# A change to a kernel

A Trainium2 kernel in raw Bass. Each change is traced through the code before it is run; then its result is given, and at the end why.

## The inputs

The reference program's inputs, by name, type and shape:

~~~text
L0_attn_hidden_states: float32 [4, 1024, 256]
L0_attn_Wq: float32 [256, 256]
L0_attn_bq: float32 [256]
L0_attn_Wk: float32 [256, 256]
L0_attn_bk: float32 [256]
L0_attn_Wv: float32 [256, 256]
L0_attn_bv: float32 [256]
L0_attn_Wo: float32 [256, 256]
L0_attn_bo: float32 [256]
L0_attn_emb_rel_k: float32 [1, 9, 16]
L0_attn_emb_rel_v: float32 [1, 9, 16]
L0_ffn_gate_w: float32 [256, 8]
L0_ffn_gate_b: float32 [8]
L0_ffn_w1: float32 [8, 256, 1024]
L0_ffn_w3: float32 [8, 256, 1024]
L0_ffn_w2: float32 [8, 1024, 256]
~~~

## The kernel

This version passes the check below. Parts that the changes do not touch are left out, as marked.

~~~python
import concourse.bass as bass
from concourse import mybir
from contextlib import ExitStack
F32 = mybir.dt.float32
BF16 = mybir.dt.bfloat16
F16 = mybir.dt.float16
ALU = mybir.AluOpType
ACT = mybir.ActivationFunctionType
AX = mybir.AxisListType
P = 128
NB, L, E = 4, 1024, 256
H, D = 16, 16
T = NB * L
NT = T // P
TB = L // P
KC = E // P
CH = 512
NC = T // CH
CT = CH // P
W = 4
# ... lines 21 to 29 left out
SIDE = P // 2
# ... lines 31 to 38 left out
TS = 2 * P
XE = E + 4
NS = 2 * T // TS + X - 1
# ... lines 42 to 45 left out
ST = TS // P
# ... lines 47 to 51 left out
def scratch(nc):
    def dram(name, shape, dt):
        return nc.dram_tensor(name, shape, dt, kind="Internal").ap()
    return dict(
        xn=dram("xn_rows", [T + ST * P, E], F32),
# ... lines 57 to 61 left out
        slots=dram("slot_table", [NS * TS, 4], F32),
        moe=dram("expert_sums", [T + ST * P, E], F32),
    )
def held_over(nc, ctx, stacks):
    def sb(name, shape, dt=F32):
        return ctx.enter_context(nc.sbuf_tensor(name, shape, dt))
    def sem(name):
        return ctx.enter_context(nc.semaphore(name))
# ... lines 70 to 74 left out
    rows = sb("rows", [P, 2, CT, XE])
    spare_rows = rows[:, 1].rearrange("p i e -> p (i e)")
    tab = spare_rows[:, 0:4 * NS * ST].rearrange("p (n f) -> p n f", f=4)
    cols = [spare_rows[:, (4 + i) * NS * ST:(5 + i) * NS * ST] for i in range(3)]
    ws = big[:, 0:2 * KC * F].rearrange("p (m k f) -> p m k f", m=2, k=KC)
    return dict(
        wo=big[:, 2 * KC * F:].rearrange("p (k e) -> p k e", k=KC), bob=spare_rows[:, 7 * NS * ST:7 * NS * ST + E],
        rv=spare_rows[:, 7 * NS * ST + E:7 * NS * ST + E + D], c_in=sem("c_in"),
        tab=tab, token=cols[0].bitcast(mybir.dt.int32), mine=cols[1], gate=cols[2],
        tab_in=sems("tab_in"), token_ok=sem("token_ok"),
        w2s=w2s, area=area, w_in=sems("w_in"),
        kw=big[:].rearrange("p (u e) -> p u e", u=2), ws=ws, rows=rows,
        xr=rows[:, 0].rearrange("p (u i) e -> p u i e", u=2),
# ... lines 88 to 90 left out
        up=sb("up", [P, 2, NS]), down=sb("down", [P, 2, NS]),
# ... lines 92 to 100 left out
def stores_out(nc, ctx, held):
    def sem(name):
        return ctx.enter_context(nc.semaphore(name))
    return dict(
        part=[held["area"][:, i].bitcast(F16).rearrange("p (a t) -> p a t", a=2 * KC) for i in range(PARTS)],
        vrow=held["area"][:, 2].rearrange("p (i e) -> p i e", i=CT), rows=held["rows"],
        st_xn=sem("st_xn"), st_rows=sem("st_rows"), st_v=sem("st_v"), st_pad=sem("st_pad"),
        st_part=[sem(f"st_part{i}") for i in range(PARTS)])
def load_stack(eng, dr, stacks, g, u, row, came):
    for dst, src, parts in ((stacks["qs"], dr["sq"], Q_PARTS), (stacks["ks"], dr["sk"], K_PARTS)):
# ... lines 111 to 113 left out
def gather_rows(nc, dr, xr, token, came, s, u):
    for i in range(ST):
        nc.gpsimd.indirect_dma_start(
            out=xr[:, u, i, 0:E], out_offset=None, in_=dr["xn"],
            in_offset=bass.IndirectOffsetOnAxis(ap=token[:, s * ST + i:s * ST + i + 1], axis=0)).then_inc(came[u], 16)
def load_window(eng, dr, t, qw, kw, came):
    q_v = dr["q"].rearrange("(n p) e -> n p e", p=P)
    k_v = dr["k"][0:T, :].rearrange("(n p) e -> n p e", p=P)
    eng.dma_start(qw, q_v[t]).then_inc(came, 16)
    eng.dma_start(kw, bass.AP(k_v[t].tensor, k_v[t].offset, [[E, P], [1, NM * E]])).then_inc(came, 16)
def norm_and_project(nc, c, dr, x, Wq, bq, Wk, bk, Wv, bv, rel_k, gate_w, gate_b, band, logits, size, w1, w3, wsum, stacks, stores, held):
    with ExitStack() as ctx:
# ... lines 126 to 129 left out
        def sem(name):
            return ctx.enter_context(nc.semaphore("a_" + name))
# ... lines 132 to 157 left out
        qrow, krow = (stores["rows"][:, i, :, 0:E] for i in range(2))
# ... lines 159 to 180 left out
        with nc.Block() as block:
            @block.sync
            def _(sp):
# ... lines 184 to 186 left out
                for i, src in enumerate((bq, bk)):
                    sp.dma_start(bcol[:, i, :], src.rearrange("(k p) -> p k", p=P),
                                 allow_slow_non_contiguous=True).then_inc(w_in, 16)
                    sp.dma_start(brow[:, i, :], src.rearrange("(o e) -> o e", o=1).broadcast_to([P, E])).then_inc(w_in, 16)
                sp.dma_start(bvb[:], bv.rearrange("(o e) -> o e", o=1).broadcast_to([P, E])).then_inc(w_in, 16)
# ... lines 192 to 195 left out
                sp.dma_start(gb[:], gate_b.rearrange("(o e) -> o e", o=1).broadcast_to([P, X])).then_inc(w_in, 16)
                sp.wait_ge(const_ok, 1)
                for a in (dr["k"], dr["v"]):
                    for r in (0, W + T):
                        sp.dma_start(a[r:r + W, :], zpad[:]).then_inc(st_pad, 16)
                rows_xn = dr["xn"][0:T].rearrange("(n i p) e -> n p i e", p=P, i=CT)
# ... lines 202 to 206 left out
                def put_part(n, b, u, p):
                    sp.wait_ge(part_ok[p], n + 1)
                    for a, parts in enumerate((dr["sq"], dr["sk"])):
                        for k in range(KC):
                            rows = parts[p, b, 2 * k:2 * k + 2, :, :, u * CH:(u + 1) * CH].rearrange("g h d c -> (g h d) c")
                            sp.dma_start(rows, part[p][:, a * KC + k, :]).then_inc(st_part[p], 16)
                def chunk(n, u, b):
# ... lines 214 to 216 left out
                    sp.dma_start(rows_view(dr["v"], W)[n], vrow).then_inc(st_v, 16)
                    sp.wait_ge(krow_ok, n + 1)
                    sp.dma_start(rows_view(dr["q"])[n], qrow).then_inc(st_rows, 16)
                    sp.dma_start(rows_view(dr["k"], W)[n], krow).then_inc(st_rows, 16)
                    put_part(n, b, u, 1)
                    if n == NC - 2:
                        for p in range(PARTS):
                            sp.wait_ge(st_part[p], 16 * 2 * KC * 2)
                        load_stack(sp, dr, stacks, 0, 0, 0, stacks["in1"])
# ... lines 226 to 234 left out
            def _(pool):
# ... lines 236 to 249 left out
                nc.gpsimd.tensor_tensor(rk[:], relk[:].rearrange("p (m o) -> p m o", o=1).broadcast_to([P, NM, 8]),
                                        hmask[:].rearrange("p (o h) -> p o h", o=1).broadcast_to([P, NM, 8]),
                                        ALU.mult).then_inc(const_ok, 1)
            @block.vector
            def _(dve):
                def normed(n):
# ... lines 256 to 263 left out
                    nc.vector.tensor_tensor(mv[:, 0, :], st[:, :, 1], st[:, :, 4], ALU.add)
                    nc.vector.tensor_tensor(mv[:, 1, :], st[:, :, 1], st[:, :, 4], ALU.subtract)
                    link(nc.vector.tensor_tensor(mv[:, 2, :], st[:, :, 2], st[:, :, 5], ALU.add), 2)
                    nc.vector.tensor_scalar(mv[:, 0, :], mv[:, 0, :], 0.5, None, ALU.mult)
                    nc.vector.tensor_scalar(mv[:, 2, :], mv[:, 2, :], 1.0 / E, EPS, ALU.mult, ALU.add)
                    link(nc.vector.scalar_tensor_tensor(out=mv[:, 1, :], in0=mv[:, 1, :], scalar=0.25, in1=mv[:, 1, :],
                                                        op0=ALU.mult, op1=ALU.mult), 3)
                    nc.vector.tensor_tensor(std[:], mv[:, 1, :], mv[:, 2, :], ALU.add).then_inc(var_ok, 1)
# ... lines 272 to 279 left out
                def values(n):
                    dve.wait_ge(v_ok, n + 1)
                    after(dve, st_v, 16 * n)
                    for u in range(2):
                        src = pv[:, u, :].rearrange("p (i e) -> p i e", i=2)
                        b = bvb[:].rearrange("p (o e) -> p o e", o=1).broadcast_to([P, 2, E])
                        last = nc.vector.tensor_tensor(vrow[:, 2 * u:2 * u + 2, :], src, b, ALU.add)
                    last.then_inc(v_out, 1)
                def relative(n):
                    dve.wait_ge(rel_ok, n + 1)
                    for i in range(CT):
                        o = (i % 2) * RG
                        nc.vector.tensor_tensor(logits[:, n * CT + i, :], pv[:, i // 2, o + RELW:o + RG], gb[:], ALU.add)
                        src = pv[:, i // 2, o:o + RELW].rearrange("p (c m h) -> p c m h", c=2, m=NM)
                        for k in range(KC):
                            last = nc.vector.tensor_tensor(
                                band[:, n * CT + i, :, k * 8:(k + 1) * 8], src[:, k, :, :],
                                c["edge"][:, n * CT + i, :].rearrange("p (m o) -> p m o", o=1).broadcast_to([P, NM, 8]),
                                ALU.add)
                    last.then_inc(rel_out, 1)
                def chunk(n, u, b):
# ... lines 301 to 305 left out
                    for a in range(2):
                        rows = slice(a * KC, (a + 1) * KC)
                        last = nc.vector.scalar_tensor_tensor(out=part[1][:, rows, :], in0=qkT[:, rows, :], scalar=size[:, a:a + 1],
                                                              in1=part[0][:, rows, :], op0=ALU.mult, op1=ALU.subtract)
                    last.then_inc(part_ok[1], 1)
                    relative(n)
                def sizes():
                    steps = [0]
                    def then(ins):
                        steps[0] += 1
                        ins.then_inc(size_ok, 1)
                        dve.wait_ge(size_ok, steps[0])
                    dve.wait_ge(square_ok, 2)
                    dve.wait_ge(norm_ok, 1)
                    then(nc.vector.scalar_tensor_tensor(out=bound[:], in0=pv[:, 0, :].rearrange("p (a e) -> p a e", a=2),
                                                        scalar=float(E), in1=bound[:], op0=ALU.mult, op1=ALU.add))
# ... lines 322 to 324 left out
                    then(nc.vector.scalar_tensor_tensor(out=most[:, 3:4], in0=most[:, 1:2], scalar=2.0, in1=most[:, 2:3],
                                                        op0=ALU.mult, op1=ALU.add))
# ... lines 327 to 334 left out
                    nc.vector.tensor_scalar(size[:, 2:3], size[:, 2:3], float(D) ** -0.5, None, ALU.mult).then_inc(most_ok, 1)
# ... lines 336 to 340 left out
            def _(act):
# ... lines 342 to 349 left out
                def chunk(n, u, b):
# ... lines 351 to 363 left out
                    for a in range(2):
                        rows = slice(a * KC, (a + 1) * KC)
                        last = nc.scalar.activation(part[0][:, rows, :], qkT[:, rows, :], ACT.Copy, scale=size[:, a:a + 1])
# ... lines 367 to 460 left out
class Route:
    def __init__(self, nc, ctx, logits, dst, meta, spare, table, iota_e, slot_expert):
        def sb(name, shape, dt=F32):
            return ctx.enter_context(nc.sbuf_tensor("r_" + name, shape, dt))
        def sem(name):
            return ctx.enter_context(nc.semaphore("r_" + name))
        I32 = mybir.dt.int32
        self.nc, self.logits, self.dst, self.meta, self.spare = nc, logits, dst, meta, spare
        self.table, self.iota_e, self.slot_expert = table, iota_e, slot_expert
        self.iota_k = sb("iota_k", [P, T // TS])
        self.iota_s = sb("iota_s", [P, NS])
        self.iota_i = sb("iota_i", [P, NS], I32)
# ... lines 473 to 478 left out
        self.first = sb("first", [P, 2, NT])
# ... lines 480 to 486 left out
        self.over = sb("over", [P, X, T // TS])
        self.slots = sb("slots", [P, X])
# ... lines 489 to 492 left out
        self.where = sb("where", [P, 2, NT])
        self.past = sb("past", [P, NS, X])
# ... lines 495 to 498 left out
    def constants(self, pool):
        nc = self.nc
        count = [0]
        def then(ins):
            count[0] += 1
            ins.then_inc(self.made, 1)
            pool.wait_ge(self.made, count[0])
        then(nc.gpsimd.iota(self.iota_i[:], [[1, NS]], base=0, channel_multiplier=0))
        then(nc.gpsimd.memset(self.tri[:], 1.0))
        then(nc.gpsimd.memset(self.ones[:], 1.0))
        then(nc.gpsimd.affine_select(out=self.tri[:], in_=self.tri[:], compare_op=ALU.is_gt, fill=0.0, base=0,
                                     pattern=[[1, P]], channel_multiplier=-1))
# ... lines 511 to 514 left out
        then(nc.gpsimd.tensor_copy(self.spare[:], self.iota_t[:, NT:NT + 1]))
# ... lines 516 to 527 left out
    def choose(self, dve):
        nc = self.nc
        iota_e, first, hot, rest, scan, ends = self.iota_e, self.first, self.hot, self.rest, self.scan, self.ends
        place, meta, eg, m, slot_expert = self.place, self.meta, self.eg, self.m, self.slot_expert
        def then(ins):
            self.steps += 1
            ins.then_inc(self.chain, 1)
            dve.wait_ge(self.chain, self.steps)
        def over_x(a):
            return a.rearrange("p (n o) -> p n o", o=1).broadcast_to([P, NT, X])
        def over_n(a):
            return a.rearrange("p (o e) -> p o e", o=1).broadcast_to([P, NT, X])
        dve.wait_ge(self.made, self.CONST)
        then(nc.vector.tensor_scalar(self.iota_k[:], self.iota_i[:, 0:T // TS], float(TS), None, ALU.mult))
        for k, src in ((0, self.logits), (1, rest)):
            then(nc.vector.tensor_reduce(m[:, k, :], src[:], AX.X, ALU.max))
            then(nc.vector.tensor_tensor(self.eq, src[:], over_x(m[:, k, :]), ALU.is_equal))
            then(nc.vector.scalar_tensor_tensor(out=self.cand, in0=self.eq, scalar=-float(X), in1=over_n(iota_e[:]),
                                                op0=ALU.mult, op1=ALU.add))
            then(nc.vector.tensor_reduce(first[:, k, :], self.cand, AX.X, ALU.min))
            then(nc.vector.tensor_scalar_add(first[:, k, :], first[:, k, :], float(X)))
            then(nc.vector.tensor_tensor(hot[:, k], over_n(iota_e[:]), over_x(first[:, k, :]), ALU.is_equal))
            if k == 0:
                then(nc.vector.scalar_tensor_tensor(out=rest[:], in0=hot[:, 0], scalar=FAR, in1=self.logits[:],
                                                    op0=ALU.mult, op1=ALU.add))
        nc.vector.tensor_tensor(self.chosen[:], hot[:, 0], hot[:, 1], ALU.add).then_inc(self.chosen_ok, 1)
        nc.vector.tensor_tensor(self.gap[:], m[:, 1, :], m[:, 0, :], ALU.subtract).then_inc(self.gap_ok, 1)
    def settle(self, dve):
        nc = self.nc
        iota_e, first, hot, rest, scan, ends = self.iota_e, self.first, self.hot, self.rest, self.scan, self.ends
        place, meta, eg, m, slot_expert = self.place, self.meta, self.eg, self.m, self.slot_expert
        def then(ins):
            self.steps += 1
            ins.then_inc(self.chain, 1)
        def over_x(a):
            return a.rearrange("p (n o) -> p n o", o=1).broadcast_to([P, NT, X])
        def over_n(a):
            return a.rearrange("p (o e) -> p o e", o=1).broadcast_to([P, NT, X])
        KMAX = T // TS
        dve.wait_ge(self.eg_ok, 1)
        then(nc.vector.tensor_scalar_add(self.sg[:], eg[:], 1.0))
        yield
        then(nc.vector.tensor_copy(meta[:, :, 3], first[:, 0, :]))
        yield
        then(nc.vector.reciprocal(rest[:, :, 0], self.sg[:]))
        yield
        then(nc.vector.tensor_tensor(meta[:, :, 1], eg[:], rest[:, :, 0], ALU.mult))
        yield
        then(nc.vector.tensor_tensor(meta[:, :, 2], rest[:, :, 0], meta[:, :, 1], ALU.subtract))
        yield
        dve.wait_ge(self.count_ok, 1)
        total = self.counts[:, 1]
        then(nc.vector.tensor_copy(scan[:, 0], total))
        yield
        a, step = 0, 1
        while step < NT:
            then(nc.vector.tensor_copy(scan[:, 1 - a, 0:step, :], scan[:, a, 0:step, :]))
            yield
            then(nc.vector.tensor_tensor(scan[:, 1 - a, step:, :], scan[:, a, step:, :], scan[:, a, 0:NT - step, :], ALU.add))
            yield
            a, step = 1 - a, 2 * step
        then(nc.vector.tensor_tensor(self.over[:], scan[:, a, NT - 1, :].rearrange("p (e o) -> p e o", o=1).broadcast_to([P, X, KMAX]),
                                     self.iota_k[:].rearrange("p (o k) -> p o k", o=1).broadcast_to([P, X, KMAX]), ALU.is_gt))
        yield
        then(nc.vector.tensor_reduce(self.slots[:], self.over[:], AX.X, ALU.add))
        yield
        then(nc.vector.tensor_copy(ends[:, 0, :], self.slots[:]))
        yield
        b, step = 0, 1
        while step < X:
            then(nc.vector.tensor_copy(ends[:, 1 - b, 0:step], ends[:, b, 0:step]))
            yield
            then(nc.vector.tensor_tensor(ends[:, 1 - b, step:], ends[:, b, step:], ends[:, b, 0:X - step], ALU.add))
            yield
            b, step = 1 - b, 2 * step
        then(nc.vector.tensor_tensor(self.start[:], ends[:, b, :], self.slots[:], ALU.subtract))
        yield
        then(nc.vector.tensor_scalar(self.start[:], self.start[:], float(TS), None, ALU.mult))
        yield
        then(nc.vector.tensor_tensor(place[:], scan[:, a], total, ALU.subtract))
        yield
        then(nc.vector.tensor_tensor(place[:], place[:], self.counts[:, 0], ALU.add))
        yield
        then(nc.vector.tensor_tensor(place[:], place[:], over_n(self.start[:]), ALU.add))
        yield
        for k in range(2):
            then(nc.vector.tensor_tensor(self.pick[:, k], hot[:, k], place[:], ALU.mult))
            yield
            then(nc.vector.tensor_reduce(self.where[:, k, :], self.pick[:, k], AX.X, ALU.add))
            yield
        then(nc.vector.tensor_tensor(self.past[:], self.iota_s[:].rearrange("p (s o) -> p s o", o=1).broadcast_to([P, NS, X]),
                                     ends[:, b, :].rearrange("p (o e) -> p o e", o=1).broadcast_to([P, NS, X]), ALU.is_ge))
        yield
        then(nc.vector.tensor_reduce(slot_expert[:], self.past[:], AX.X, ALU.add))
        yield
        then(nc.vector.tensor_scalar_min(slot_expert[:], slot_expert[:], float(X - 1)))
# ... lines 624 to 629 stand in the diff
    X1 = TB * HG
    FOLDS = 4
    MLEAD = 9
    AHEAD = 46
    LEADS = [AHEAD - XS] + [min(12 + 2 * (g - 1), 20) for g in range(1, NG)]
    TURN0, TURN1 = 22, 59
    HALF = X1 // 2
    FIRST_ROWS = 2 * MROWS * HG
    COUNT_AT, SETTLE_AT = 1, 2
    NEAR_AT, BATCH = 4, 3
    B1, B2, BP = 2, 3, 4
    SUMS = 5
    SPREAD_AT = 26
    N_SUMS = -(-(NT + ST) // SUMS)
    with ExitStack() as ctx:
        def sb(name, shape, dt=F32):
            return ctx.enter_context(nc.sbuf_tensor("t_" + name, shape, dt))
        def ps(name, shape, dt=F32):
            return ctx.enter_context(nc.psum_tensor("t_" + name, shape, dt))
        def sem(name):
            return ctx.enter_context(nc.semaphore("t_" + name))
        def sems(name):
            return [sem(f"{name}{i}") for i in range(2)]
        qs, ks, in1, in2 = stacks["qs"], stacks["ks"], stacks["in1"], stacks["in2"]
        lows, highs = slice(0, ROWS), slice(SIDE, STACK + ROWS)
        vx = sb("vx", [P, 2, TB, HG * VW])
        vv = held["area"][:, 0].rearrange("p (u i v) -> p u i v", u=2, v=HG * D)
        pr = sb("pr", [P, BP, HG, CH])
        mx = sb("mx", [P, HG, TB])
        seen = held["area"][:, 3].bitcast(BF16).rearrange("p (u l) -> p u l", u=2)
        mparts = sb("mparts", [P, 4, HG, TB], F16)
        mt = sb("mt", [2 * HG * TB, P], F16)
        ot = sb("ot", [P, CH])
        zero = sb("zero", [P, ST, XE])
        tab, token, tab_in, token_ok = (held[n] for n in ("tab", "token", "tab_in", "token_ok"))
        CHUNK = 8 * ST
        qw = stores["vrow"][:, 0:2, :]
# ... lines 667 to 673 stand in the diff
        s1 = ps("s1", [P, B1, L])
        s2 = ps("s2", [P, B2, CH])
        po = ps("po", [P, CH])
        vin, pad_ok, vx_ok = sems("vin"), sem("pad_ok"), sem("vx_ok")
        zeros_ok = sem("zeros_ok")
        s1_ok, mx_ok, chain, mparts_ok, mt_ps_ok, mt_ok, m_in = (
            sem("s1_ok"), sem("mx_ok"), sem("chain"), sem("mparts_ok"), sem("mt_ps_ok"), sem("mt_ok"), sem("m_in"))
        s2_ok, exp_ok, pv_ok, ot_ok, otT_ok, oa_ok = (
            sem("s2_ok"), sem("exp_ok"), sem("pv_ok"), sem("ot_ok"), sem("otT_ok"), sem("oa_ok"))
        N_STACK = 2 * ROWS // D
        ws, wh, wl, xr, xh, xl, up, down = (held[n] for n in ("ws", "wh", "wl", "xr", "xh", "xl", "up", "down"))
        x_in, ws_in, xt_ps, xt_ok, xl_ok, wh_ok, wl_ok = (
            held[n] for n in ("x_in", "ws_in", "xt_ps", "xt_ok", "xl_ok", "wh_ok", "wl_ok"))
        w2s, w_in = held["w2s"], held["w_in"]
        ones = sb("ones", [2 * X, P])
        diag = sb("diag", [2 * X, 2 * X])
        wmax = sb("wmax", [2 * X, 1])
        bound = sb("bound", [P, 2, X])
        slot_is = sb("slot_is", [P, NS, X])
        picked = sb("picked", [P, NS, X])
        slot_bound = sb("slot_bound", [P, 2, NS])
        ones_ok, wt_ok, wb_ok, setup, up_ok, near_ok = (
            sem("ones_ok"), sem("wt_ok"), sem("wb_ok"), sem("setup"), sem("up_ok"), sem("near_ok"))
        W_TURN, B_TURN, X_TURN = 6, 14, 24
        vd = dr["v"][W:W + T, :].rearrange("(b i p) (g v) -> b g p i v", p=P, i=TB, v=HG * D)
        def turn(u, n):
            return (u * XS + n) % B2
        def freed(g, u, n):
            return g * XS + n - 2 + (1 if u == 0 and n < 2 else 0)
        def value_turn(k):
            half, i = k // TB, k % TB
            return half * TB * HG + max(3 * i + 11, HG * (i + 1) + 2)
        def first_passed(g, n):
            if g == 0 and n < TURN0:
                return XS + LEADS[0] + -(-(2 - LEADS[0]) * (n + 1) // TURN0)
            if g == 0:
                return XS + 2 + min(-(-XS * (n + 1 - TURN0) // (TURN1 - TURN0)),
                                    XS + max(0, -(-(LEADS[1] - 2) * (n + 1 - TURN1) // (XS - TURN1))))
            more = LEADS[min(g + 1, NG - 1)]
            return min(NG * XS, XS * (g + 1) + LEADS[g] + -(-(XS + more - LEADS[g]) * (n + 1) // XS))
        def rows_turn(g):
            return XS - MLEAD if g else TURN1
        def rows_tile(g, half=1):
            if g == 0:
                return (first_passed(0, TURN0) + 1) // 2
            return (first_passed(g - 1, rows_turn(g - 1)) + 1) // 2
        def tile_of(n):
            return n // CT % HG, n // HALF * CT + n % CT
        def far_pieces(tile, half):
            pieces = []
            for r in range(2):
                first = tile * P + r * SIDE - W
                a, b = max(first, half * CH), min(first + SIDE + 2 * W, half * CH + CH)
                if a < b:
                    pieces.append((r, a - half * CH, b - a, a - (tile * P - W)))
            return pieces
        route = Route(nc, ctx, logits, dst, meta, spare, table, iota_e, slot_expert)
        with nc.Block() as block:
            @block.sync
            def _(sp):
                def load1(g, u):
                    load_stack(sp, dr, stacks, g, u, 0, in1)
                def load_values(b, gg, u):
                    sp.dma_start(vv[:, u], vd[b, gg]).then_inc(vin[u], 16)
                def load2(g, b, gg, u):
                    load_values(b, gg, u)
                    load_stack(sp, dr, stacks, g, u, STACK, in2)
                def half_maximum(u, half):
                    sp.wait_ge(mt_ok, half + 1)
                    for j in range(MROWS):
                        for h in range(HG):
                            row = (j * HG + h) * TB + half * CT
                            sp.dma_start(qs[SIDE + j:SIDE + j + 1, u, h, half * CH:(half + 1) * CH].rearrange("o (i t) -> o i t", t=P),
                                         mt[row:row + CT, :]).then_inc(m_in, 16)
                def maximum(g, u):
                    sp.wait_ge(mt_ok, g + 2)
# ... lines 750 to 756 stand in the diff
                for p in range(PARTS):
                    sp.wait_ge(stores["st_part"][p], 16 * 2 * KC * NC)
                load_values(0, 0, 0)
                half_maximum(0, 0)
                load2(1, 0, 1, 1)
                def step(g, b2, g2, u, more1=True, more2=True):
                    maximum(g + 1, 1 - u)
                    if more1:
                        sp.wait_ge(s1_ok, X1 * (g + 2))
                        load1(g + 3, 1 - u)
                    if more2:
                        sp.wait_ge(pv_ok, 2 * TB * (g + 1))
                        load2(g + 2, b2, g2, u)
                sp.wait_ge(s1_ok, X1)
                load1(2, 0)
# ... lines 772 to 779 stand in the diff
                for r in range(NB - 2):
                    for v in range(4):
                        step(4 * r + 2 + v, r + 1, v, v % 2)
                        piece = slice((4 * r + v) * SUMS, min((4 * r + v + 1) * SUMS, NT + ST))
                        if piece.start < NT + ST:
                            sp.dma_start(sums[:, piece], zero[:, 0:1, 0:E].broadcast_to(
                                [P, piece.stop - piece.start, E])).then_inc(sums_out, 16)
                step(10, 3, 0, 0)
                step(11, 3, 1, 1)
                step(12, 3, 2, 0)
                step(13, 3, 3, 1, more1=False)
                step(14, 0, 0, 0, more1=False, more2=False)
                sp.wait_ge(sums_out, 16 * N_SUMS)
                def expert(s):
                    return sp.value_load(table[0:1, s:s + 1], min_val=0, max_val=X - 1)
                def load_split(s, m):
                    sp.dma_start(ws[:, m], (w1, w3)[m][expert(s)].rearrange("(k p) f -> p k f", p=P)).then_inc(ws_in[m], 16)
                def load_second(s):
                    sp.dma_start(w2s[:, s], w2[expert(s)].rearrange("(k p) f -> p k f", p=P)).then_inc(w_in[s], 16)
                sp.wait_ge(band_ok, NT)
# ... lines 800 to 806 stand in the diff
                sp.wait_ge(vx_ok, NG)
                load_second(0)
                load_second(1)
                c_in, rv = held["c_in"], held["rv"]
                sp.dma_start(held["wo"], Wo.rearrange("(k p) e -> p k e", p=P)).then_inc(c_in, 16)
                sp.dma_start(held["bob"], bo.rearrange("(o e) -> o e", o=1).broadcast_to([P, E])).then_inc(c_in, 16)
                for m in range(NM):
                    r = m * (H // 2)
                    sp.dma_start(rv[r:r + H // 2, :], rel_v[0, m:m + 1, :].broadcast_to([H // 2, D])).then_inc(c_in, 16)
                for m in range(2):
                    sp.wait_ge(wl_ok, NPC * (m + 1))
                    load_split(1, m)
            @block.gpsimd
            def _(pool):
                nc.gpsimd.memset(vx[:], 0.0).then_inc(pad_ok, 1)
                pool.wait_ge(pad_ok, 1)
                nc.gpsimd.memset(vx[:].rearrange("p u i (h v) -> p (u i h) v", v=VW)[:, :, D:D + 1], 1.0).then_inc(pad_ok, 1)
                route.constants(pool)
                nc.gpsimd.memset(zero[:], 0.0).then_inc(zero_ok, 1)
                pool.wait_ge(zero_ok, 1)
                nc.gpsimd.tensor_copy(zero[:, 0, E:E + 1], spare[:])
                nc.gpsimd.tensor_scalar(zero[:, 1, E:E + 1], spare[:], float(P), None, ALU.add).then_inc(zero_ok, 1)
                def products(t, u, k):
                    pool.wait_ge(win_in[u], 32 * (k + 1))
                    held = kw[:, u, :].rearrange("p (m e) -> p m e", m=NM)
                    nc.gpsimd.tensor_tensor(held, held, qw[:, u:u + 1, :].broadcast_to([P, NM, E]), ALU.mult).then_inc(mul_ok, 1)
                def fold(t, u):
                    terms = kw[:, u, :].rearrange("p (q d) -> p q d", d=D)
                    pool.wait_ge(mul_ok, t + 1)
                    for f in range(FOLDS):
                        w = D >> (f + 1)
                        if f < FOLDS - 1:
                            nc.gpsimd.tensor_tensor(terms[:, :, 0:w], terms[:, :, 0:w], terms[:, :, w:2 * w],
                                                    ALU.add).then_inc(fold_ok, 1)
                            pool.wait_ge(fold_ok, (FOLDS - 1) * t + f + 1)
                        else:
                            nc.gpsimd.tensor_tensor(dot[:, u, :].rearrange("p (q o) -> p q o", o=1), terms[:, :, 0:w],
                                                    terms[:, :, w:2 * w], ALU.add).then_inc(sum_ok, 1)
                    pool.wait_ge(sum_ok, t + 1)
                def add_to_band(t, u):
                    scores = band[:, t, :, :].rearrange("p m h -> p (m h)")
                    nc.gpsimd.tensor_tensor(scores, scores, dot[:, u, :], ALU.add).then_inc(band_ok, 1)
# ... lines 849 to 860 stand in the diff
                pool.wait_ge(route.dst_ok, 1)
                for t in range(NT):
                    if t % BATCH == 0:
                        pool.wait_ge(mparts_ok, NEAR_AT + 2 + t // BATCH)
                    products(t, t % 2, t // 2)
                    fold(t, t % 2)
                    if t < NT - 2:
                        load_window(pool, dr, t + 2, qw[:, t % 2, :], kw[:, t % 2, :], win_in[t % 2])
                    add_to_band(t, t % 2)
                    if t % BATCH == BATCH - 1 or t == NT - 1:
                        for r in range(t // BATCH * BATCH, t + 1):
                            send(r)
                for i, part in enumerate((slice(0, CHUNK), slice(CHUNK, NS * ST))):
                    pool.wait_ge(tab_in[i], 16)
                    nc.gpsimd.tensor_copy(token[:, part], tab[:, part, 0]).then_inc(token_ok, 1)
                    pool.wait_ge(token_ok, i + 1)
                    if i == 0:
                        for n in range(2):
                            gather_rows(nc, dr, xr, token, x_in, n, n)
                nc.gpsimd.memset(ones[:], 1.0).then_inc(ones_ok, 1)
                pool.wait_ge(up_ok, 1)
                pool.wait_ge(pv_ok, 2 * TB * (NG - 1))
                for n in range(2 * NPC):
                    m, k, cols = n // NPC, n % NPC // 2, slice(n % 2 * (F // 2), (n % 2 + 1) * (F // 2))
                    pool.wait_ge(ws_in[m], 16)
                    nc.gpsimd.tensor_scalar(wh[:, 0, m, k, cols], ws[:, m, k, cols], up[:, m, 0:1], None, ALU.mult).then_inc(wh_ok, 1)
            @block.tensor
            def _(pe):
                def pass1(at):
                    tile, half = at // 2, at % 2
                    g, u, buf = tile // X1, tile // X1 % 2, tile % B1
                    h, i = tile_of(tile % X1)
                    if half == 0:
                        if tile % X1 == 0:
                            pe.wait_ge(in1[u], 16 * N_STACK * (g // 2 + 1))
                        for behind in (g - 1, g):
                            if behind >= 0 and tile == rows_tile(behind):
                                pe.wait_ge(mt_ok, behind + 2)
                        after(pe, mx_ok, tile - B1 + 1)
                    last = nc.tensor.matmul(s1[:, buf, half * CH:(half + 1) * CH], qs[lows, u, h, i * P:(i + 1) * P],
                                            ks[lows, u, h, half * CH:(half + 1) * CH], start=True, stop=True, tile_position=(0, 0))
                    if half == 1:
                        last.then_inc(s1_ok, 1)
                def pass2(g, u, n):
                    half, i, h, bank = n // (TB * HG), n // HG % TB, n % HG, turn(u, n)
                    after(pe, exp_ok, freed(g, u, n))
                    far = far_pieces(i, half)
                    last = nc.tensor.matmul(s2[:, bank, :], ks[highs, u, h, i * P:(i + 1) * P],
                                            qs[highs, u, h, half * CH:(half + 1) * CH],
                                            start=True, stop=not far, tile_position=(SIDE, 0))
                    for x, (r, a, m, j) in enumerate(far):
                        last = nc.tensor.matmul(s2[:, bank, a:a + m], c["eye"][SIDE:P, r, :], c["far"][SIDE:P, r, j:j + m],
                                                start=False, stop=(x == len(far) - 1), tile_position=(SIDE, 0))
                    last.then_inc(s2_ok, 1)
                def values(g, u, k, part):
                    half, i = k // TB, k % TB
                    cols = slice(part * (CH // 2), (part + 1) * (CH // 2))
                    if part == 0:
                        pe.wait_ge(exp_ok, g * XS + HG * (k + 1))
                        if i == 0:
                            after(pe, oa_ok, 2 * g + half)
                    for h in range(HG):
                        last = nc.tensor.matmul(po[h * VW:(h + 1) * VW, cols], vx[:, u, i, h * VW:(h + 1) * VW],
# ... lines 924 to 946 left out
                def first_slot(n):
# ... lines 948 to 956 left out
                    if n == X_TURN:
                        pe.wait_ge(x_in[0], 16 * ST)
                        for j in range(KC):
                            for i in range(ST):
# ... lines 961 to 1005 left out
            def _(dve):
# ... lines 1007 to 1009 left out
                def maxima(b, v):
                    g, u = NG // NB * b + v, v % 2
                    def parts(s, before):
# ... lines 1013 to 1018 left out
                        nc.vector.tensor_tensor(neg_v[:, b, v, :, s], mparts[:, 0, :, s], mparts[:, 1, :, s], ALU.add).then_inc(mparts_ok, 1)
                    for n in range(X1):
# ... lines 1021 to 1023 left out
                        nc.vector.tensor_tensor_reduce(
                            out=seen[:, buf, :], in0=s1[:, buf, :], in1=c["hide"][:, (TB - 1 - row) * P:(TB - 1 - row) * P + L],
                            scale=1.0, scalar=LOW, op0=ALU.add, op1=ALU.max, accum_out=mx[:, h, row:row + 1]).then_inc(mx_ok, 1)
# ... lines 1027 to 1046 left out
                def then(ins):
                    steps[0] += 1
                    ins.then_inc(tail_ok, 1)
                    dve.wait_ge(tail_ok, steps[0])
                def set_up():
                    done = [0]
                    def then(ins):
                        done[0] += 1
                        ins.then_inc(setup, 1)
                        dve.wait_ge(setup, done[0])
# ... lines 1057 to 1059 left out
                    then(nc.vector.tensor_tensor(slot_is[:], iota_e[:].rearrange("p (o e) -> p o e", o=1).broadcast_to([P, NS, X]),
                                                 slot_expert[:].rearrange("p (s o) -> p s o", o=1).broadcast_to([P, NS, X]),
# ... lines 1062 to 1064 left out
                    for m in range(2):
                        then(nc.vector.tensor_tensor(picked[:], slot_is[:],
                                                     bound[:, m:m + 1, :].broadcast_to([P, NS, X]), ALU.mult))
                        then(nc.vector.tensor_reduce(slot_bound[:, m, :], picked[:], AX.X, ALU.add))
# ... lines 1069 to 1072 left out
                def take_share(tiles, heads):
                    rows = oa[:, tiles, heads, :]
                    share = neg[:, tiles, heads].rearrange("p n (h o) -> p n h o", o=1)
                    nc.vector.tensor_tensor(rows, rows, share.broadcast_to(list(rows.shape)), ALU.mult)
# ... lines 1077 to 1084 left out
                nc.vector.tensor_tensor(band[:], band[:], bmax[:].rearrange("p n (o h) -> p n o h", o=1).broadcast_to(
                    [P, NT, NM, H]), ALU.add).then_inc(near_ok, 1)
# ... lines 1087 to 1178 left out
def finish_and_experts(nc, c, dr, held, x, Wo, bo, rel_v, band, oa, w1, w3, w2, table, slot_expert, out):
    with ExitStack() as ctx:
# ... lines 1181 to 1184 left out
        def sem(name):
            return ctx.enter_context(nc.semaphore("e_" + name))
# ... lines 1187 to 1192 left out
        tab, token, mine, gate, tab_in, token_ok = (held[n] for n in ("tab", "token", "mine", "gate", "tab_in", "token_ok"))
        sg = sb("sg", [P, 2, TS])
        hT = sb("hT", [P, FC, TS])
        y = sb("y", [P, 2, ST, E])
        px = ps("px", [P, KC, TS])
        pa = ps("pa", [P, PA, 2, TS])
        py = ps("py", [P, ST, CH])
# ... lines 1200 to 1206 left out
        R = NM * HH
# ... lines 1208 to 1224 left out
        on = sb("on", [P, 2, E])
# ... lines 1226 to 1237 left out
        sums_v, out_v = (a.rearrange("(n p i) e -> n p (i e)", p=P, i=CT) for a in (dr["moe"][0:T, :], out))
        def windows(n):
            v = dr["v"][0:T, :].rearrange("(n p) e -> n p e", p=P)[n]
            return bass.AP(v.tensor, v.offset, [[E, P], [1, NM * E]])
        def slots(eng, body):
            for s in range(NS):
# ... lines 1244 to 1250 left out
        with nc.Block() as block:
            @block.sync
            def _(sp):
# ... lines 1254 to 1260 left out
                def slot(s, u, k, tiles=True):
                    if not isinstance(s, int) or 0 < s < NS - 1:
                        sp.wait_ge(y_ps, s)
                        load(s + 1, 1 - u)
                    if not isinstance(s, int) or s < NS - 2:
                        load_split(s + 2, 0)
                        load_split(s + 2, 1)
                slots(sp, slot)
                sp.wait_ge(r_out, 16 * NT)
                sp.wait_ge(y_out[0], 32 * ((NS + 1) // 2))
                sp.wait_ge(y_out[1], 32 * (NS // 2))
# ... lines 1272 to 1275 left out
            def _(pool):
                def put(s, u, k):
# ... lines 1278 to 1281 left out
                    for i in range(ST):
                        nc.gpsimd.indirect_dma_start(
                            out=dr["moe"], out_offset=bass.IndirectOffsetOnAxis(ap=token[:, s * ST + i:s * ST + i + 1], axis=0),
                            in_=y[:, u, i, :], in_offset=None, compute_op=ALU.add).then_inc(y_out[u], 16)
                def add_rows(t, u, k):
                    pool.wait_ge(res_ok, t + 1)
                    pool.wait_ge(y_out[u], 32 * (k + 1))
                    nc.gpsimd.indirect_dma_start(
                        out=dr["moe"], out_offset=bass.IndirectOffsetOnAxis(ap=rows_at[:, t:t + 1], axis=0),
                        in_=res[:, u, :], in_offset=None, compute_op=ALU.add).then_inc(r_out, 16)
# ... lines 1292 to 1294 left out
                def products(t, u, k):
                    pool.wait_ge(v_in[u], 32 * (k + 1))
                    after(pool, res_ok, t - 1)
                    nc.gpsimd.tensor_tensor(xb[:, u, :], xt[:, u, :], bob, ALU.add)
                    after(pool, on_ok, t - 1)
                    for k in range(2):
                        cols = slice(k * P, (k + 1) * P)
                        nc.gpsimd.tensor_tensor(
                            prod[:, u, :, cols].rearrange("p m (h d) -> p m h d", d=D),
                            vs[:, u, :, cols].rearrange("p m (h d) -> p m h d", d=D),
                            e[:, u, k * R:(k + 1) * R].rearrange("p (m h o) -> p m h o", h=HH, o=1).broadcast_to([P, NM, HH, D]),
# ... lines 1306 to 1309 left out
                def slot(s, u, k, tiles=True):
                    tiles = tiles and not (isinstance(s, int) and s >= TSLOTS)
                    if 0 < s < NS - 1:
                        pool.wait_ge(xt_ps, s)
                        gather_rows(nc, dr, xr, token, x_in, s + 1, 1 - u)
# ... lines 1315 to 1330 left out
                for s in range(NS):
                    slot(s, s % 2, s // 2, tiles=s < TSLOTS)
                put(NS - 1, (NS - 1) % 2, (NS - 1) // 2)
                pool.wait_ge(y_out[0], 32 * ((NS + 1) // 2))
                pool.wait_ge(y_out[1], 32 * (NS // 2))
            @block.tensor
            def _(pe):
                def columns(s, u, k):
                    pe.wait_ge(x_in[u], 16 * ST * (k + 1))
                    after(pe, xl_ok, s)
                    for j in range(KC):
                        for i in range(ST):
# ... lines 1343 to 1353 left out
                def outputs(s, u, f):
# ... lines 1355 to 1357 left out
                    for i in range(ST):
# ... lines 1359 to 1391 left out
                def slot(s, u, k, tiles=True):
                    first, final = isinstance(s, int) and s == 0, isinstance(s, int) and s == NS - 1
                    pe.wait_ge(xl_ok, s + 1)
                    pe.wait_ge(wl_ok, 2 * NPC * (s + 1))
                    for f in range(FC):
# ... lines 1397 to 1401 left out
                        elif not first:
# ... lines 1403 to 1410 left out
                slots(pe, slot)
            @block.scalar
            def _(act):
# ... lines 1414 to 1423 left out
                def keep_outputs(s, u, k):
# ... lines 1425 to 1427 left out
                    for i in range(ST):
                        last = nc.scalar.activation(y[:, u, i], py[:, i, 0:E], ACT.Copy, scale=gate[:, s * ST + i:s * ST + i + 1])
# ... lines 1430 to 1440 left out
                def slot(s, u, k, tiles=True):
                    first, final = isinstance(s, int) and s == 0, isinstance(s, int) and s == NS - 1
                    for f in range(FC):
# ... lines 1444 to 1452 left out
                        if f == LAG - 1 and not first:
# ... lines 1454 to 1459 left out
                slots(act, slot)
            @block.vector
            def _(dve):
# ... lines 1463 to 1467 left out
                def totals(t, j):
                    dve.wait_ge(e_ok, t + 1)
                    link(nc.vector.tensor_reduce(es[:].rearrange("p (k h) -> p k h", k=2), e[:, j, :].rearrange("p (k m h) -> p k h m", k=2, h=HH),
                                             AX.X, ALU.add))
                    linked(t, 1)
                    link(nc.vector.tensor_tensor(z[:], es[:], oa[:, t, :, D], ALU.add))
                    linked(t, 2)
                    link(nc.vector.reciprocal(rz[:], z[:]))
                def window_sum(t, j, part):
                    dve.wait_ge(prod_ok, 2 * t + part + 1)
                    cols = slice(part * P, (part + 1) * P)
                    link(nc.vector.tensor_reduce(o1[:, cols], prod[:, j, :, cols].rearrange("p m e -> p e m"), AX.X, ALU.add))
                def rows(t, j):
                    linked(t, 5)
                    link(nc.vector.tensor_tensor(o2[:].rearrange("p (h d) -> p h d", d=D), o1[:].rearrange("p (h d) -> p h d", d=D),
                                                 oa[:, t, :, 0:D], ALU.add))
# ... lines 1484 to 1486 left out
                    link(nc.vector.tensor_tensor(o3[:], o2[:], prow[:, 0, :], ALU.add))
                    linked(t, 7)
                    after(dve, on_ps_ok, t - 1)
                    nc.vector.tensor_tensor(on[:, j, :].rearrange("p (h d) -> p h d", d=D),
                                            o3[:].rearrange("p (h d) -> p h d", d=D),
                                            rz[:].rearrange("p (h o) -> p h o", o=1).broadcast_to([P, H, D]),
                                            ALU.mult).then_inc(on_ok, 1)
                def result(t, j):
                    dve.wait_ge(att_ok, t + 1)
                    after(dve, r_out, 16 * (t - 1))
                    nc.vector.tensor_tensor(res[:, j, :], prow[:, 1, :], xb[:, j, :], ALU.add).then_inc(res_ok, 1)
# ... lines 1498 to 1507 left out
                def gates():
                    for i in range(2):
                        dve.wait_ge(tab_in[i], 16)
                    nc.vector.tensor_tensor(
                        mine.rearrange("p (s i) -> p s i", i=ST), tab[:, :, 3].rearrange("p (s i) -> p s i", i=ST),
                        slot_expert[:].rearrange("p (s o) -> p s o", o=1).broadcast_to([P, NS, ST]), ALU.is_equal).then_inc(row_ok, 1)
                    dve.wait_ge(row_ok, 1)
                    nc.vector.tensor_tensor(mine, mine, tab[:, :, 2], ALU.mult).then_inc(row_ok, 1)
                    dve.wait_ge(row_ok, 2)
                    nc.vector.tensor_tensor(gate, mine, tab[:, :, 1], ALU.add).then_inc(gate_ok, 1)
                def relative_rows():
                    dve.wait_ge(set_ok, 2)
                    nc.vector.tensor_reduce(hsel[:], pick[:], AX.X, ALU.add).then_inc(rvm_ok, 1)
                    dve.wait_ge(rvm_ok, 1)
                    dve.wait_ge(c_in, 16 * (2 + NM))
                    last = nc.vector.tensor_tensor(
                        rvm[:], rv[0:R, :].rearrange("p (o d) -> p o d", o=1).broadcast_to([R, HH, D]),
                        hsel[0:R, :].rearrange("p (h o) -> p h o", o=1).broadcast_to([R, HH, D]), ALU.mult)
                    last.then_inc(rvm_ok, 1)
                def slot(s, u, k, tiles=True):
                    first, final = isinstance(s, int) and s == 0, isinstance(s, int) and s == NS - 1
                    for f in range(FC):
                        if f == 2 and first:
                            gates()
                        if f == 4 and first:
# ... lines 1533 to 1541 left out
                        stages(s, u, f, tiles, {
                            3: [(result, 1), (totals, 0)], 4: [(lambda t, j: window_sum(t, j, 0), 0)],
                            5: [(lambda t, j: window_sum(t, j, 1), 0)], 7: [(rows, 0)]})
                slots(dve, slot)
def constants(nc, c):
    with ExitStack() as ctx:
        made = ctx.enter_context(nc.semaphore("const_made"))
        with nc.Block() as block:
            @block.gpsimd
            def _(pool):
                count = [0]
                def then(ins):
                    count[0] += 1
                    ins.then_inc(made, 1)
                    pool.wait_ge(made, count[0])
# ... lines 1557 to 1574 left out
                first = c["edge"][:].rearrange("p (b i) m -> p b i m", i=TB)[:, :, 0, :]
                final = c["edge"][:].rearrange("p (b i) m -> p b i m", i=TB)[:, :, TB - 1, :]
                then(nc.gpsimd.affine_select(out=first, in_=first, compare_op=ALU.is_ge, fill=FAR, base=-W,
# ... lines 1578 to 1580 left out
def build(nc, x, Wq, bq, Wk, bk, Wv, bv, Wo, bo, rel_k, rel_v, gate_w, gate_b, w1, w3, w2, out, stages=9):
    with ExitStack() as ctx:
# ... lines 1583 to 1588 left out
        dr = scratch(nc)
# ... lines 1590 to 1593 left out
        spare = sb("spare", [P, 1])
        size = sb("size", [P, 3])
        table = sb("table", [1, NS], mybir.dt.int32)
        slot_expert = sb("slot_expert", [P, NS])
# ... lines 1598 to 1601 left out
        with ExitStack() as early:
# ... lines 1603 to 1611 left out
            norm_and_project(nc, c, dr, x, Wq, bq, Wk, bk, Wv, bv, rel_k, gate_w, gate_b, band, logits, size, w1, w3, wsum, stacks, stores, held)
            if stages < 2: return
            if stages == 2: return
            attention(nc, c, dr, stacks, stores, held, band, bmax, neg, oa, logits, dst, meta, spare, table, iota_e, slot_expert, wsum, w1, w3, w2, Wo, bo, rel_v)
            if stages < 4: return
        finish_and_experts(nc, c, dr, held, x, Wo, bo, rel_v, band, oa, w1, w3, w2, table, slot_expert, out)
# ... lines 1618 to 1634 left out
~~~

## The check

Each version is built for the chip and then run in the instruction-level simulator with its race detector on. The run must end, and the outputs must be finite and agree with the reference within bounds. A version can fail by a data race, a semaphore race, a deadlock, NaN or inf, wrong values, a read of memory that it has not written, or a refusal by the build. The simulator fills memory that was never written with NaN and refuses most reads of bytes that still belong to an earlier tile. The race detector takes semaphore waits and drains, with what follows from them, as order. Queue order serves between TensorE's matmuls and transposes, except in the row-tile case below; on another engine it does not order a compute instruction's write after an earlier compute instruction's read, whatever the distance. It also counts as data races, when nothing orders them, two engines on one PSUM bank and 32-partition quadrant, reads included; two matmuls from different row tiles of one tiling mode into one bank and quadrant; and two Pool instructions in which different Q7 cores both read or both write the same 16 partitions, the cores being counted from each operand's start partition. A wait on an engine's compute instruction covers its earlier compute instructions. Most reads of SBUF or PSUM bytes last written under another tensor's name are refused, padding included.

## Change 1, to the kernel above

~~~diff
--- before.py
+++ after.py
@@ -624,6 +624,18 @@
         yield
         then(nc.vector.tensor_copy(self.table[:], slot_expert[0:1, :]))
         yield
+        tile, rows = self.first, NS * ST
+        then(nc.vector.tensor_scalar(tile[:], self.where[:], (1 - P) / 2, 1.0 / P, ALU.add, ALU.mult))
+        yield
+        then(nc.vector.tensor_scalar(tile[:], tile[:], 2.0 ** 23, None, ALU.add))
+        yield
+        then(nc.vector.tensor_scalar(tile[:], tile[:], -2.0 ** 23, None, ALU.add))
+        yield
+        then(nc.vector.tensor_scalar(self.where[:], self.where[:], float(rows), None, ALU.mult))
+        yield
+        then(nc.vector.scalar_tensor_tensor(out=self.where[:], in0=tile[:], scalar=1.0 - P * rows, in1=self.where[:],
+                                            op0=ALU.mult, op1=ALU.add))
+        yield
         nc.vector.tensor_copy(self.dst[:], self.where[:].rearrange("p k n -> p n k")).then_inc(self.dst_ok, 1)
 def attention(nc, c, dr, stacks, stores, held, band, bmax, neg, oa, logits, dst, meta, spare, table, iota_e, slot_expert, wsum, w1, w3, w2, Wo, bo, rel_v):
     XS = 2 * TB * HG
@@ -667,7 +679,7 @@
         kw = held["kw"]
         dot = sb("dot", [P, 2, NM * H])
         sent, zero_ok, zero_out = sem("sent"), sem("zero_ok"), sem("zero_out")
-        sums_out = sem("sums_out")
+        sums_out, empty_ok = sem("sums_out"), sem("empty_ok")
         win_in = sems("win_in")
         mul_ok, sum_ok, band_ok, fold_ok = sem("mul_ok"), sem("sum_ok"), sem("band_ok"), sem("fold_ok")
         tail_ok, share_ok = sem("tail_ok"), sem("share_ok")
@@ -750,7 +762,7 @@
                     for j in range(MROWS):
                         sp.dma_start(qs[SIDE + j:SIDE + j + 1, u].rearrange("o h (i t) -> o (h i) t", t=P),
                                      mt[j * X1:(j + 1) * X1, :]).then_inc(m_in, 16)
-                zeros = dr["slots"].rearrange("(r i p) f -> i p r f", p=P, i=ST)
+                slots_v = dr["slots"].rearrange("(p n) f -> p n f", p=P)
                 load_stack(sp, dr, stacks, 0, 0, STACK, in2)
                 load_stack(sp, dr, stacks, 1, 1, 0, in1)
                 sp.wait_ge(stores["st_v"], 16 * NC)
@@ -772,8 +784,8 @@
                 half_maximum(0, 1)
                 step(0, 0, 2, 0)
                 sp.wait_ge(zero_ok, 2)
-                for i in range(ST):
-                    sp.dma_start(zeros[i], zero[:, i:i + 1, E:XE].broadcast_to([P, NS, XE - E])).then_inc(zero_out, 16)
+                sp.wait_ge(empty_ok, 3)
+                sp.dma_start(slots_v, tab).then_inc(zero_out, 16)
                 sp.dma_start(dr["xn"][T:T + ST * P].rearrange("(i p) e -> p i e", p=P), zero[:, :, 0:E]).then_inc(zero_out, 16)
                 step(1, 0, 3, 1)
                 sums = dr["moe"].rearrange("(n p) e -> p n e", p=P)
@@ -800,7 +812,6 @@
                 load_split(0, 0)
                 load_split(0, 1)
                 sp.wait_ge(sent, 32 * NT)
-                slots_v = dr["slots"].rearrange("(n p) f -> p n f", p=P)
                 for i, part in enumerate((slice(0, CHUNK), slice(CHUNK, NS * ST))):
                     sp.dma_start(tab[:, part], slots_v[:, part]).then_inc(tab_in[i], 16)
                 sp.wait_ge(mx_ok, NG * X1)
@@ -849,12 +860,17 @@
                     pool.wait_ge(band_ok, t + 1)
                 def send(t):
                     if t == 0:
-                        pool.wait_ge(zero_out, 16 * (ST + 1))
+                        pool.wait_ge(zero_out, 32)
                     for k in range(2):
                         nc.gpsimd.indirect_dma_start(
                             out=dr["slots"], out_offset=bass.IndirectOffsetOnAxis(ap=dst[:, t, k:k + 1], axis=0),
                             in_=meta[:, t, :], in_offset=None).then_inc(sent, 16)
                 pool.wait_ge(stores["st_rows"], 32 * NC)
+                nc.gpsimd.memset(tab, 0.0).then_inc(empty_ok, 1)
+                pool.wait_ge(empty_ok, 1)
+                empty = tab.rearrange("p (s i) f -> p s i f", i=ST)
+                for i in range(ST):
+                    nc.gpsimd.tensor_scalar(empty[:, :, i, 0], spare[:].broadcast_to([P, NS]), float(P * i), None, ALU.add).then_inc(empty_ok, 1)
                 pool.wait_ge(stores["st_v"], 16 * NC)
                 for t in range(2):
                     load_window(pool, dr, t, qw[:, t, :], kw[:, t, :], win_in[t])
~~~

### Trace

1. The diff in order.
 - `settle` gains five chained `then` steps on `self.first` (as `tile`) and `self.where`, before the cast copy into `self.dst`.
 - Semaphore `empty_ok` is added.
 - The `zeros` view is replaced by `slots_v`, with `(p n) f` in place of the later `(n p) f`.
 - The two stores that initialised `slots` from `zero` become one store from `tab`, behind `empty_ok` 3.
 - The old `slots_v` definition goes, and the `tab` loads now use the new view.
 - The `zero_out` wait in `send` changes from `16 * (ST + 1)` to 32.
 - Pool gains a memset of `tab` and two `tensor_scalar` writes into its column 0.

2. Sizes. TS = 256, ST = 2, T = 4096, NT = 32, and NS = 32 + X - 1. The line giving X is left out; X = 8 is taken for examples, so NS = 39 and `rows` = 78. The table has NS*TS = 128*78 rows. The `(p n) f` view has shape [128, 78, 4], the same shape as `tab`.

3. Is the new layout consistent with its readers? Slot position q has column n = q//128 and partition p = q%128. Row p of the new view starts at p*78, so the wanted index is p*78 + n = (q - 128n)*78 + n = 78q + n*(1 - 128*78). The last `scalar_tensor_tensor` computes exactly this from `where*rows` and `tile*(1.0 - P*rows)`, provided `tile` is n. Readers take `token[:, s*ST+i]` and `tab[:, :, 3]`, which are unchanged views of columns n. The algebra holds.

4. Initialisation of `tab`. It lies in `rows[:, 1]`, the source of the `krow` stores. Pool waits `st_rows` 32*NC before the memset; each chunk adds 32, so all stores have read. The memset raises `empty_ok` to 1 and Pool waits on it. Then for i = 0, 1, `empty[:, :, i, 0]` is [128, NS] with input `spare` broadcast, giving T + p + 128*i. That adds 2, total 3, and SP waits 3. `spare` is written in `route.constants` under a waited `then`. The operands are SBUF fp32 on Pool, starting at partition 0, so each core touches only its own partitions. The two writes interleave in distinct elements. This is legal and ordered.

5. Semaphore counts. `zero_out` now receives 16 from `slots_v` and 16 from `xn`, total 32, which `send` awaits at t = 0. SP later reloads `tab` after `sent` 32*NT; every send follows Pool's wait on `zero_out` 32, so the store's read of `tab` is finished before the reload. Does the new SP wait close a cycle? Pool reaches the new instructions after constants and the `st_rows` wait. `st_rows` comes from stores issued by the earlier block's SP, so no wait there leads back to `step(1, ...)`. The cycle is not formed.

6. Is `self.first` free as scratch? Its printed readers are the in-place `tensor_scalar_add` and the `hot` comparison in `choose` and `meta[:, :, 3]` in `settle`, all earlier in the chain. Shapes [P, 2, NT] match `where`. `where` is read by nothing printed except the new steps and the `dst` copy. The driver that consumes the yields, including its chain waits, is left out; the new steps use the same `then`/`yield` form as their neighbours.

7. What range of q occurs? `tri` keeps `is_gt` of j - p, a strict triangle, so `counts[:, 0]` should be an exclusive count; the matmul itself is left out. `scan - total` is exclusive over tiles, and `start` is `(ends - slots)*TS`. The first expert with tokens therefore starts at q = 0, and positions 0, 1, 2, ... are taken by real tokens.

8. Does the rounding give n? The first step gives (q - 63.5)/128 = n + (r - 63.5)/128, within 0.4961 of n. The second adds 2^23 and writes fp32, and the third subtracts it.
 - Last column: n = 77, r = 127 gives 77.496. The sum lies above 2^23, where the fp32 spacing is 1, so it becomes 8388685 and tile = 77. Correct.
 - Middle: q = 128 gives 1 - 0.496 = 0.504. The sum 8388608.504 becomes 8388609, tile = 1. Correct.
 - First: q = 0 gives -0.49609375. The sum is 8388607.5039, which is below 2^23, where the spacing is 0.5. Its neighbours are 8388607.5 and 8388608, and the nearer is 8388607.5. The third step gives tile = -0.5, not 0.

9. How far does that reach? The wrong result needs a value below -0.25, so r - 63.5 < -32, hence r = 0..31. At q = 31 the value is -0.2539, giving -0.5. At q = 32 it is -0.2461, giving 0. Only n = 0 has negative inputs. Thirty-two positions fail, and step 7 says they are occupied.

10. Does a later step mend it? For q = 0: where = 0*78 = 0, then -0.5*(1 - 9984) + 0 = 4991.5. For q = 1 it is 5069.5. The `tensor_copy` into `dst` can at most round these. Rounded up, 4992 = 64*78 is row p = 64, n = 0, already the home of q = 64. Truncated, 4991 is p = 63, n = 77, in the last slot. Neither is row 0. The indices stay inside 9984, so no bounds refusal follows. With other X the half of `128*rows - 1` is likewise a half-integer, near 64*rows.

11. Consequence. Rows p = 0..31 of column 0 keep the initial record: a spare token and zero weights. If rounding is up, a misplaced entry and the rightful one at q + 64 share a row, and one is lost. If truncated, the entry sits in slot NS - 1, where `gates` compares its expert with `slot_expert`, X - 1, so `mine` becomes 0 and it gets the second weight under a wrong expert's matrices. Tokens receive wrong expert sums, all finite.

12. Could a race be reported first? In the rounding case, two sends may write one DRAM row with no wait between them, because Pool awaits no `sent` between sends. That depends on the cast and on data-dependent addresses; the wrong index does not. Other values are exact: 78*9983 is below 2^24.

13. Ranking. The certain fault is the magic-number rounding for negative inputs in the first column, which misplaces 32 routed entries on every schedule. A data race on colliding table rows is only possible. The initialisation, semaphore and layout changes close. The forecast is finite but wrong output values.

Verdict before the run: it gives wrong values (chance of passing: 5 in 100).

### Result

The version failed with a data race.

~~~text
RaceCondition: Single-core race (core 0)
WRITE(slot_table) without proper synchronization with prior op WRITE(slot_table) that updates t_sent to 32, but this WRITE only waited on t_sent >= 0. Both are SDMA packets (numbered per (queue, engine) ring, over the whole run, in the order their producers registered them): prior is packet #11 on SWDGE queue 0 (qPoolDynamic) engine 2; current is packet #12 on SWDGE queue 0 (qPoolDynamic) engine 6: different SDMA engines of one queue, and nothing but a waited semaphore orders packets across engines. Remedy: wait the earlier DMA's semaphore before issuing the later one, or keep every packet of  [cut]
Prior Instruction I-1967 :  PL DMACopy out=[dt.float32@slot_table_set:[[4, 9984], [1, 4]]] in=[dt.float32@meta_set:[[128, 128], [1, 4]], dt.int32@dst_set+1:[[64, 128], [1, 1]], R[Pool_last_index_1965]] queue=qPoolDynamic mode=Copy oob_is_err=True cce_op=AluOpType.bypass single_packet=False ant_dge_precooked=False  update:S[t_sent]+=16
Current Instruction I-1970 :  PL DMACopy out=[dt.float32@slot_table_set:[[4, 9984], [1, 4]]] in=[dt.float32@meta_set+4:[[128, 128], [1, 4]], dt.int32@dst_set+2:[[64, 128], [1, 1]], R[Pool_last_index_1968]] queue=qPoolDynamic mode=Copy oob_is_err=True cce_op=AluOpType.bypass single_packet=False ant_dge_precooked=False  update:S[t_sent]+=16
~~~

## Trying a fix

Steps 8 to 10 found the misplaced index, step 12 this race. The prior WRITE, I-1967 (`dst_set+1`, t = 0, k = 1), and the current I-1970 (`dst_set+2`, t = 1, k = 0) write `slot_table` without a wait on `t_sent`; the message's remedy is cut. Unique rows are needed.

~~~diff
--- before.py
+++ after.py
@@ -628,7 +628,7 @@
         then(nc.vector.tensor_scalar(tile[:], self.where[:], (1 - P) / 2, 1.0 / P, ALU.add, ALU.mult))
         yield
-        then(nc.vector.tensor_scalar(tile[:], tile[:], 2.0 ** 23, None, ALU.add))
-        yield
-        then(nc.vector.tensor_scalar(tile[:], tile[:], -2.0 ** 23, None, ALU.add))
+        then(nc.vector.tensor_scalar(tile[:], tile[:], 1.5 * 2.0 ** 23, None, ALU.add))
+        yield
+        then(nc.vector.tensor_scalar(tile[:], tile[:], -1.5 * 2.0 ** 23, None, ALU.add))
         yield
         then(nc.vector.tensor_scalar(self.where[:], self.where[:], float(rows), None, ALU.mult))
~~~

With 1.5 * 2**23 every sum lies between 2**23 and 2**24, where fp32 spacing is 1. An input of -0.496 then gives `tile` 0, and later columns keep their values, so each position has its own row and the sends no longer overlap. Both constants are exact in fp32, and no count or space changes. The remaining risk is a second fault in the `tab` initialisation or the left-out chain waits, which the race hid. Chance of passing: 88 in 100.

The patched version passed the check.

The run confirms that the two new constants clear the race and that the outputs agree with the reference in the simulator; the patched version was not run on a chip. It does not show which rows collided. The patch cures the fault, with no wait added and nothing of the change given up. Adding `P` to the sum before the rounding and taking it off `tile` afterwards would also keep the sum above 2^23.

## Why change 1 failed

Rounding to a whole number by adding a large positive constant is sure only where every sum falls between 2^23 and 2^24, where fp32 values are 1 apart. The Trainium skill (VectorE: DVE Perf Modes) gives FP32 compute, and its DMA page says that the write of an earlier DMA is not ordered before a later DMA, even through one engine or queue, unless the earlier DMA's semaphore is waited for. Before the change distinct positions served directly as rows. On a chip a shared row loses one entry; even a truncating cast would misplace entries (not run).

The trace in hindsight. Steps 8 to 10 found the arithmetic, and 32 positions recounts correctly. Step 12 named the race; step 13 went wrong by calling it "only possible" and ranking wrong values first.

Step 10 left the cast open as "can at most round". It did not note that 4991 + 78q is always odd, so both half-up and half-to-even reach 78(q + 64). Once the first expert holds more than 64 entries, that row has a second writer. The 9984 rows in the message are 39 * 256, so X is 8 as in the trace's example; with 4096 tokens choosing two of 8 experts, that is very likely.

`send` issues every `indirect_dma_start` with `.then_inc(sent, 16)` and no wait on `sent`, so the duplicate row of these two sends is caught during the run, before any output is compared. Truncation alone would likely have left wrong values first.

Step 12's note that the other values are exact holds: 78*9983 is 778674, below 2^24. Step 11 is too broad on the truncating case: column 3 of `meta` holds the token's first choice (`first[:, 0, :]`), so `mine` becomes 0 only where that choice is not X - 1. The misplaced entries of step 11 have the same cause as the race and are absent from the patched version.

To carry over. When a change rounds by adding 2^23, check the smallest input: a negative input puts the sum just under 2^23, where the spacing is 0.5. When the result indexes scatters that no wait orders, follow the wrong values to a duplicate row, because the race is met before the output comparison.
